# A change to a kernel

A Trainium2 kernel in raw Bass. Each change is traced through the code before it is run; then its result is given, and at the end why.

## The reference

~~~python
import numpy as np
import jax
import jax.numpy as jnp
def _softmax(x, axis=-1):
    return jax.nn.softmax(x, axis=axis)
def _gelu(x):
    return jax.nn.gelu(x, approximate=True)
def _silu(x):
    return jax.nn.silu(x)
def _sigmoid(x):
    return jax.nn.sigmoid(x)
def _layernorm(x, axis=-1, eps=1e-05):
    m = jnp.mean(x, axis=axis, keepdims=True)
    v = jnp.var(x, axis=axis, keepdims=True)
    return (x - m) / jnp.sqrt(v + eps)
def _scatter_add(tgt, idx, src, axis=0):
    return tgt.at[idx].add(src)
def _segment_sum(src, seg, n):
    return jax.ops.segment_sum(src, seg, n)
kernel_name = 'mk_rec_standalone_d1_rec_r8_6679c5'
def setup_inputs(seed: int=0):
    np.random.seed(seed)
    _w = jnp.asarray
    def _rec_inputs():
        import jax
        import jax.numpy as jnp
        _rk = jax.random.key(seed)
        r_x = 0.00021031 + 1.00007 * jax.random.normal(jax.random.fold_in(_rk, 1), (2048, 64, 128), jnp.float32)
        return r_x
    r_x = _rec_inputs()
    def _L0_rec_setup():
        import jax, jax.numpy as jnp
        import numpy as np
        NUM_FEATURES = 64
        _IU, _JU = np.triu_indices(NUM_FEATURES, k=1)
        key = jax.random.key(seed)
        x = jax.random.normal(key, (512, NUM_FEATURES, 128), dtype=jnp.float32)
        return {'x': x}
    _L0_rec_all = _L0_rec_setup()
    _L0_rec_in = {k: v for k, v in _L0_rec_all.items() if k in ()}
    del _L0_rec_all
    return {'r_x': r_x}
def reference(r_x):
    import jax
    import jax.numpy as jnp
    def _L0_rec_ref(x):
        import jax, jax.numpy as jnp
        import numpy as np
        NUM_FEATURES = 64
        _IU, _JU = np.triu_indices(NUM_FEATURES, k=1)
        gram = jnp.einsum('bfd,bgd->bfg', x, x)
        return gram[:, _IU, _JU]
    y = _L0_rec_ref(r_x)
    return y
_drawn_inputs = setup_inputs
def setup_inputs(seed=0):
    import zlib
    import numpy as np
    out = dict(_drawn_inputs(seed))
    spreads = {}
    factors = {}
    for name, (base, spread) in spreads.items():
        noise = np.random.default_rng([zlib.crc32(name.encode()), seed]).standard_normal(out[name].shape)
        drawn = base * np.exp(spread * noise) if base else spread * noise
        out[name] = jnp.asarray(drawn.astype(out[name].dtype))
    for name, factor in factors.items():
        out[name] = (out[name] * factor).astype(out[name].dtype)
    return out
~~~

## The kernel

This version passes the check below.

~~~python
def build(nc, x, out):
    import concourse.bass as bass
    import concourse.mybir as mybir
    from contextlib import ExitStack
    fp32 = mybir.dt.float32
    ALU = mybir.AluOpType
    P = 128
    BLK = 32
    B, F, D = x.shape
    NOUT = out.shape[1]
    HF = F // 2
    FPP = 8
    UB = P * FPP // F
    HP = P // 2
    UNITS = B // UB
    PAIRS = UB // 2
    GU = BLK // PAIRS
    GROUPS = UNITS // GU
    SG = 2
    SU = SG * GU
    STORES = GROUPS // SG
    XS, TS, XTS, GS, QS = 8, 4, 4, 4, 2
    BODY = QS * SU
    TURNS = UNITS // BODY
    BG = BODY // GU
    PBODY = 2 * GU
    STEP = TS // 2
    PTURNS = UNITS // PBODY
    assert BODY % XS == BODY % XTS == PBODY % XS == PBODY % XTS == PBODY % GS == 2 * PBODY % TS == 0
    assert PBODY % STEP == 0
    assert UNITS == TURNS * BODY == PTURNS * PBODY
    N0 = sum(F - 1 - i for i in range(HF))
    N1 = NOUT - N0
    SQ = HF * F + HF
    UPPER = [(0, i, 2) for i in range(0, HF - 2, 2)] + [(0, HF - 2, 1), (0, HF - 1, 1)]
    LOWER = [(1, i, 2) for i in range(0, HF - 2, 2)] + [(1, HF - 2, 1)]
    BOTH = [piece for pair in zip(UPPER, LOWER) for piece in pair] + [UPPER[-1]]
    NP = len(BOTH)
    STORE_AT = SU - 2
    x_units = x.rearrange("(u b) (g t) d -> u (b g) (t d)", b=UB, t=FPP)
    out_stores = out.rearrange("(s g b h) n -> s h b g n", g=SG, b=BLK, h=2)
    with ExitStack() as ctx:
        def sb(name, shape):
            return ctx.enter_context(nc.sbuf_tensor(name, shape, fp32))
        def sem(name):
            return ctx.enter_context(nc.semaphore(name))
        x_sb = sb("x_sb", [P, XS, FPP * D])
        xt_sb = sb("xt_sb", [P, XTS, UB * F])
        gram_sb = sb("gram_sb", [P, 2, F, BLK])
        square = sb("square", [P, QS, SG, SQ])
        upper = sb("upper", [P, QS, SG, N0])
        lower = sb("lower", [P, QS, SG, N1])
        ident = sb("ident", [P, P])
        xt_ps = ctx.enter_context(nc.psum_tensor("xt_ps", [P, TS, FPP, HP], fp32))
        gram_ps = ctx.enter_context(nc.psum_tensor("gram_ps", [P, GS, F, PAIRS], fp32))
        ident_zeroed = sem("ident_zeroed")
        ident_ready = sem("ident_ready")
        padded = sem("padded")
        loaded = [sem(f"loaded{s}") for s in range(XS)]
        begun = sem("begun")
        transposed = sem("transposed")
        moved = sem("moved")
        grams = sem("grams")
        evicted = sem("evicted")
        swapped = sem("swapped")
        packed = sem("packed")
        packed_up = sem("packed_up")
        packed_low = sem("packed_low")
        stored = [sem(f"stored{s}") for s in range(QS)]
        block = ctx.enter_context(nc.Block())
        def known(turn):
            return isinstance(turn, int)
        def turns(eng, body):
            body(0)
            with eng.Fori(1, TURNS) as turn:
                body(turn)
        def store_half(eng, turn, s, g0, g1, half):
            p0, rows, cols = ((0, upper, slice(0, N0)), (HF, lower, slice(N0, NOUT)))[half]
            for h in range(2):
                q0 = h * F + p0
                eng.dma_start(out_stores[turn * QS + s, h, :, g0:g1, cols],
                              rows[q0:q0 + BLK, s, g0:g1, :]).then_inc(stored[s], 16)
        def pack(eng, copy, done, before, s, g0, g1, pieces, apart):
            for n, (half, i, count) in enumerate(pieces):
                rows, j0 = ((upper, 0), (lower, HF))[half]
                if before is not None:
                    eng.wait_ge(done, before + n - apart + 1)
                elif n >= apart:
                    eng.wait_ge(done, n - apart + 1)
                width = F - 1 - j0 - i
                at = sum(F - 1 - j0 - r for r in range(i))
                start = (s * SG + g0) * SQ + (j0 + i + 1) * HF + i
                src = bass.AP(square[:, :, :, :].tensor, start,
                              [[QS * SG * SQ, P], [SQ, g1 - g0], [HF + 1, count], [HF, width]])
                dst = rows[:, s, g0:g1, at:at + count * width].rearrange("p a (r j) -> p a r j", r=count)
                copy(dst, src).then_inc(done, 1)
        @block.gpsimd
        def _(pool):
            nc.gpsimd.memset(ident[:, :], 0.0).then_inc(ident_zeroed, 1)
            pool.wait_ge(ident_zeroed, 1)
            nc.gpsimd.affine_select(out=ident[:, :], in_=ident[:, :], compare_op=ALU.not_equal, fill=1.0,
                                    base=0, pattern=[[-1, P]], channel_multiplier=1).then_inc(ident_ready, 1)
            pool.wait_ge(padded, 1)
            for n in range(STORES - 1):
                turn, s = n // QS, n % QS
                pool.wait_ge(swapped, (n + 1) * SG)
                if turn > 0:
                    pool.wait_ge(stored[s], turn * 64)
                pack(pool, nc.gpsimd.tensor_copy, packed, n * NP if n else None, s, 0, SG, BOTH, 2)
            pool.wait_ge(swapped, GROUPS - 1)
            pool.wait_ge(stored[QS - 1], (TURNS - 1) * 64)
            pack(pool, nc.gpsimd.tensor_copy, packed, (STORES - 1) * NP, QS - 1, 0, SG - 1, BOTH, 2)
        @block.sync
        def _(sp):
            def body(turn):
                for k in range(BODY):
                    if not (known(turn) and k < XS):
                        sp.wait_ge(transposed, 2 * (turn * BODY + k - XS + 1))
                    sp.dma_start(x_sb[:, k % XS, :], x_units[turn * BODY + k]).then_inc(loaded[k % XS], 16)
            turns(sp, body)
            t, s = TURNS - 1, QS - 1
            sp.wait_ge(packed, (STORES - 1) * NP)
            for half in range(2):
                store_half(sp, t, s - 1, 0, SG, half)
            sp.wait_ge(packed, STORES * NP)
            for half in range(2):
                store_half(sp, t, s, 0, SG - 1, half)
            sp.wait_ge(packed_low, len(LOWER))
            store_half(sp, t, s, SG - 1, SG, 1)
            sp.wait_ge(packed_up, len(UPPER))
            store_half(sp, t, s, SG - 1, SG, 0)
            for s in range(QS):
                sp.wait_ge(stored[s], 64 * (TURNS + (s == QS - 1)))
        @block.tensor
        def _(pe):
            def transpose_unit(turn, k):
                pe.wait_ge(loaded[k % XS], 16 * (turn * (PBODY // XS) + k // XS + 1))
                if not (known(turn) and turn * 2 * PBODY + 2 * k < TS):
                    pe.wait_ge(moved, turn * 2 * PBODY + 2 * k + 2 - TS)
                pe.sem_inc(begun, 1)
                for t in range(FPP):
                    for half in range(2):
                        p0 = half * HP
                        last = nc.tensor.transpose(xt_ps[:, (2 * k + half) % TS, t, :],
                                                   x_sb[p0:p0 + HP, k % XS, t * D:(t + 1) * D],
                                                   ident[p0:p0 + HP, p0:p0 + HP])
                        if t == FPP - 1:
                            last.then_inc(transposed, 1)
            def gram_unit(turn, k):
                pe.wait_ge(moved, 2 * (turn * PBODY + k + 1))
                if not (known(turn) and turn * PBODY + k < GS):
                    pe.wait_ge(evicted, turn * PBODY + k - GS + 1)
                for m in range(PAIRS):
                    for h in range(2):
                        xb = xt_sb[:, k % XTS, (2 * m + h) * F:(2 * m + h + 1) * F]
                        last = nc.tensor.matmul(gram_ps[h * F:(h + 1) * F, k % GS, :, m], xb, xb,
                                                start=True, stop=True)
                last.then_inc(grams, 1)
            def body(turn):
                for k0 in range(0, PBODY, STEP):
                    for k in range(k0, k0 + STEP):
                        transpose_unit(turn, k)
                    if not (known(turn) and turn * PBODY + k0 < STEP):
                        for k in range(k0 - STEP, k0):
                            gram_unit(turn, k)
            pe.wait_ge(ident_ready, 1)
            body(0)
            with pe.Fori(1, PTURNS) as turn:
                body(turn)
            for k in range(PBODY - STEP, PBODY):
                gram_unit(PTURNS - 1, k)
        @block.scalar
        def _(act):
            def move_half(turn, k, half):
                act.wait_ge(transposed, 2 * (turn * BODY + k) + half + 1)
                if half == 0 and not (known(turn) and turn * BODY + k < XTS):
                    act.wait_ge(grams, turn * BODY + k - XTS + 1)
                dst = xt_sb[:, k % XTS, half * HP * FPP:(half + 1) * HP * FPP].rearrange("d (c t) -> d c t", t=FPP)
                nc.scalar.copy(dst, xt_ps[:, (2 * k + half) % TS, :, :].rearrange("d t c -> d c t")).then_inc(moved, 1)
            def store(turn, s):
                act.wait_ge(packed, (turn * QS + s + 1) * NP)
                for half in range(2):
                    store_half(act, turn, s, 0, SG, half)
            def body(turn):
                for k in range(BODY):
                    for half in range(2):
                        move_half(turn, k, half)
                    if k % SU == STORE_AT and not (known(turn) and turn == 0):
                        store(turn - 1, k // SU)
            turns(act, body)
            act.wait_ge(padded, 1)
            act.wait_ge(swapped, GROUPS)
            act.wait_ge(stored[QS - 1], (TURNS - 1) * 64)
            pack(act, nc.scalar.copy, packed_low, None, QS - 1, SG - 1, SG, LOWER, 1)
        @block.vector
        def _(dve):
            nc.vector.memset(square[:, :, :, HF * F:SQ], 0.0).then_inc(padded, 1)
            def evict_unit(turn, k):
                dve.wait_ge(grams, turn * BODY + k + 1)
                g = k // GU
                if k % GU == 0 and not (known(turn) and turn * BG + g < 2):
                    dve.wait_ge(swapped, turn * BG + g - 1)
                m = k % GU * PAIRS
                nc.vector.tensor_copy(gram_sb[:, g % 2, :, m:m + PAIRS], gram_ps[:, k % GS, :, :]).then_inc(evicted, 1)
            def swap_group(turn, g):
                for u in range(GU):
                    evict_unit(turn, g * GU + u)
                dve.wait_ge(evicted, (turn * BG + g + 1) * GU)
                s, a = g // SG, g % SG
                if a == 0 and not (known(turn) and turn == 0):
                    dve.wait_ge(packed, (turn * QS + s - QS + 1) * NP)
                nc.vector.transpose(square[:, s, a, 0:HF * F].rearrange("p (j i) -> p j i", j=F),
                                    gram_sb[:, g % 2, :, :]).then_inc(swapped, 1)
            def body(turn):
                for g in range(BG):
                    swap_group(turn, g)
            body(0)
            with dve.Fori(1, TURNS) as turn:
                body(turn)
            dve.wait_ge(padded, 1)
            dve.wait_ge(swapped, GROUPS)
            dve.wait_ge(stored[QS - 1], (TURNS - 1) * 64)
            pack(dve, nc.vector.tensor_copy, packed_up, None, QS - 1, SG - 1, SG, UPPER, 1)
_IN = "r_x"
def kernel(**inputs):
    import numpy as np
    import concourse.bacc as bacc
    from concourse import mybir
    from concourse.bass_utils import run_bass_kernel_spmd
    a = np.ascontiguousarray(inputs[_IN])
    batches, features, _ = a.shape
    nc = bacc.Bacc("TRN2", target_bir_lowering=False, num_devices=1)
    x = nc.dram_tensor("x", a.shape, mybir.dt.float32, kind="ExternalInput").ap()
    out = nc.dram_tensor("out", (batches, features * (features - 1) // 2), mybir.dt.float32,
                         kind="ExternalOutput").ap()
    build(nc, x, out)
    r = run_bass_kernel_spmd(nc, [{"x": a}], core_ids=[0])
    return r.results[0]["out"]
~~~

## The check

Each version is built for the chip and then run in the instruction-level simulator with its race detector on. The run must end, and the outputs must be finite and agree with the reference within bounds. A version can fail by a data race, a semaphore race, a deadlock, NaN or inf, wrong values, a read of memory that it has not written, or a refusal by the build. The simulator fills memory that was never written with NaN and refuses most reads of bytes that still belong to an earlier tile. The race detector takes semaphore waits and drains, with what follows from them, as order. Queue order serves between TensorE's matmuls and transposes, except in the row-tile case below; on another engine it does not order a compute instruction's write after an earlier compute instruction's read, whatever the distance. It also counts as data races, when nothing orders them, two engines on one PSUM bank and 32-partition quadrant, reads included; two matmuls from different row tiles of one tiling mode into one bank and quadrant; and two Pool instructions in which different Q7 cores both read or both write the same 16 partitions, the cores being counted from each operand's start partition. A wait on an engine's compute instruction covers its earlier compute instructions. Most reads of SBUF or PSUM bytes last written under another tensor's name are refused, padding included.

## Change 1, to the kernel above

~~~diff
--- before.py
+++ after.py
@@ -19,11 +19,11 @@
     SG = 2
     SU = SG * GU
     STORES = GROUPS // SG
-    XS, TS, XTS, GS, QS = 8, 4, 4, 4, 2
+    XS, TS, XTS, GS, QS = 16, 4, 4, 4, 2
     BODY = QS * SU
     TURNS = UNITS // BODY
     BG = BODY // GU
-    PBODY = 2 * GU
+    PBODY = 4 * GU
     STEP = TS // 2
     PTURNS = UNITS // PBODY
     assert BODY % XS == BODY % XTS == PBODY % XS == PBODY % XTS == PBODY % GS == 2 * PBODY % TS == 0
@@ -112,16 +112,24 @@
             pack(pool, nc.gpsimd.tensor_copy, packed, (STORES - 1) * NP, QS - 1, 0, SG - 1, BOTH, 2)
         @block.sync
         def _(sp):
+            def store(turn, s):
+                sp.wait_ge(packed, (turn * QS + s + 1) * NP)
+                for half in range(2):
+                    store_half(sp, turn, s, 0, SG, half)
             def body(turn):
                 for k in range(BODY):
                     if not (known(turn) and k < XS):
                         sp.wait_ge(transposed, 2 * (turn * BODY + k - XS + 1))
                     sp.dma_start(x_sb[:, k % XS, :], x_units[turn * BODY + k]).then_inc(loaded[k % XS], 16)
-            turns(sp, body)
+                    if k % SU == STORE_AT and not (known(turn) and turn < 2):
+                        store(turn - 2, k // SU)
+            body(0)
+            body(1)
+            with sp.Fori(2, TURNS) as turn:
+                body(turn)
             t, s = TURNS - 1, QS - 1
-            sp.wait_ge(packed, (STORES - 1) * NP)
-            for half in range(2):
-                store_half(sp, t, s - 1, 0, SG, half)
+            for n in range(STORES - 4, STORES - 1):
+                store(n // QS, n % QS)
             sp.wait_ge(packed, STORES * NP)
             for half in range(2):
                 store_half(sp, t, s, 0, SG - 1, half)
@@ -177,16 +185,10 @@
                     act.wait_ge(grams, turn * BODY + k - XTS + 1)
                 dst = xt_sb[:, k % XTS, half * HP * FPP:(half + 1) * HP * FPP].rearrange("d (c t) -> d c t", t=FPP)
                 nc.scalar.copy(dst, xt_ps[:, (2 * k + half) % TS, :, :].rearrange("d t c -> d c t")).then_inc(moved, 1)
-            def store(turn, s):
-                act.wait_ge(packed, (turn * QS + s + 1) * NP)
-                for half in range(2):
-                    store_half(act, turn, s, 0, SG, half)
             def body(turn):
                 for k in range(BODY):
                     for half in range(2):
                         move_half(turn, k, half)
-                    if k % SU == STORE_AT and not (known(turn) and turn == 0):
-                        store(turn - 1, k // SU)
             turns(act, body)
             act.wait_ge(padded, 1)
             act.wait_ge(swapped, GROUPS)
~~~

### Trace

1. Hunks in order.
   - Constants: `XS` goes 8→16 (`x_sb` slots, `loaded` semaphores) and `PBODY` goes 8→16, so `PTURNS` goes 16→8.
   - `sync`: gains `store`, which reads `upper`/`lower`, waits on `packed` and increments `stored`. It is called at k=6 and k=14 for `turn - 2`. Turns 0 and 1 are peeled, with `Fori(2, TURNS)` after them.
   - `sync` tail: the single store of slot `s - 1` becomes a loop over stores 12..14.
   - `scalar`: `store` and its call are removed, and with them the wait on `packed`.

2. Constants: UB=16, UNITS=128, PAIRS=8, GU=4, GROUPS=32, SU=8, STORES=16, BODY=16, TURNS=8, STEP=2. UPPER has 15+2=17 pieces and LOWER 15+1=16, so NP=33. All asserts hold: 16%16, 16%4, 32%4 and 16%2 are 0, and 8*16=128.

3. Space. `x_sb` 65536, `xt_sb` 16384, `gram_sb` 16384, `square` 4*2080*4=33280, `upper` 4*1520*4=24320, `lower` 4*496*4=7936 and `ident` 512 make 164352 bytes. The Trainium skill's SBUF page gives about 208 KiB (212992) usable per partition, so it fits. PSUM is unchanged: `xt_ps` 4 banks, `gram_ps` 4 banks. Named semaphores are 12 + 16 + 2 = 30.

4. Do `loaded` and the ring of 16 agree? SP fills slot k in each turn, one load per slot per turn. PE waits `16 * (turn * (PBODY // XS) + k // XS + 1)` = 16*(turn+1): 16 for unit 0, 64 for unit 48 (turn 3, k=0), 128 for unit 127. These are exactly the full counts of the loads of that slot. Two loads never share an in-flight semaphore, because the next load into a slot waits for the transposes of the previous occupant, which waited for its load.

5. Reuse of `x_sb`. The wait is `transposed >= 2 * (turn * BODY + k - XS + 1)`. In turn 0 all k<16 skip it and the slots are fresh. Unit 16 waits for 2, which are unit 0's two increments. Unit 127 waits for 224, which is unit 111's. The second increment sits on the last transpose of a unit, and the TensorE page says matmuls complete in program order, so all reads of that slot are finished.

6. PE body of 16. In turn 0, k0=0 skips grams and k0=2 runs `gram_unit(0,0)` and (0,1). In turn 1, k0=0 calls k=-2 and -1, i.e. units 14 and 15. The slot -2%4=2 equals 14%4, `moved` waits for 2*15=30, and `evicted` waits for 16-2-4+1=11; all are right for unit 14. The tail covers units 126 and 127. The transposing slot `(2k+half)%4` repeats with period 2 units, and the wait `moved >= 32*turn+2k-2` is the emptying of the previous two slots. At turn 1, k=0 it is 30, i.e. units 0..14 moved, so slots 0 and 1 (used by unit 14) are free. Reuse stays within the same half, hence the same row tile.

7. Are all stores issued exactly once? Turns 2..7 issue store turns 0..5, i.e. n=0..11. The tail gives n=12, 13, 14, then n=15 in its three parts. In the loop the row index is (turn-2)*2+s, spanning 0..11, in bounds. `stored[0]` ends at 8*64=512. `stored[1]` ends at 7*64 (n=1..13) + 64 + 64 = 576 = 64*(8+1). These are the closing waits.

8. Data order of a store. `sp.wait_ge(packed, (turn * QS + s + 1) * NP)`: for n=0 it is 33, for n=11 it is 396, for n=14 it is 495. Each is Pool's last increment for that store. Does every earlier piece have to be complete? The check takes a wait on an engine's compute instruction as covering its earlier compute instructions, and Pool's own waits in `pack` hold it two pieces apart. The overwrite of `upper`/`lower` slot s is held by `pool.wait_ge(stored[s], turn * 64)`: n=2 waits for 64, which only n=0's four DMAs can supply, since store 2 needs pack 2. No partial counts mix.

9. Suspicion: SP now holds loads behind `packed`, and stores lag by two turns. Can this close a cycle?
   Store m is issued after the load of unit 8(m+4)+6. That load needs 8m+23 units transposed. Before store m, Pool can finish pack m+1 and blocks at pack m+2 on `stored`. DVE then blocks only at `dve.wait_ge(packed, ...)` of store m+4's first group, after evicting units up to 8m+35. Transposing 8m+23 units needs far less evicted than that. So SP reaches the store.

10. SP's wait inside store m: pack m needs `swapped` 2(m+1), i.e. units up to 8m+7, all loaded long ago (8m+38 is already issued). It also needs store m-2, issued earlier on SP. First trip: body(2), k=6 loads unit 38 with `transposed >= 46`, 23 units. DVE can go to unit 35 before needing pack 2, which waits for store 0; that one issues next, with `packed >= 33` reachable.
   Middle trip: turn 4, k=14 loads unit 78 after 63 transposed units, then store(2,1), n=5. DVE's block is at store 9, unit 75, so there is room.
   Last trip: turn 7, k=14 loads unit 126 with 111 units transposed, then store n=11. DVE's block is store 15's first group (unit 123), which needs pack 13, which needs store 11. No cycle.

11. Tail. Store 12 waits for pack 12, which needs store 10, issued at turn 7, k=6. Pack 14 waits for `stored[0] >= 448`, met by store 12. Store 13 waits for pack 13, needing store 11. The last Pool pack and both final packs on ACT and DVE wait for `stored[1] >= 448`, met by store 13. SP issues it before waiting for `STORES * NP`=528, `packed_low` 16 and `packed_up` 17. All are reachable.

12. Those final packs: can an increment of store 15 satisfy their `stored[1] >= 448` early? Its first part comes only after `packed` 528, whose Pool pieces follow Pool's own wait for 448. So 448 is made up of n=1..13 alone.

13. Removed block on ACT: its `packed` wait served only the stores it issued. The moves have their own waits on `transposed` and `grams`, and the final ACT pack has `padded`, `swapped` and `stored`. The scalar copy operands are untouched. The store DMAs go SBUF to DRAM, legal from SP, with 32 partitions and contiguous row runs, far under 65,535 descriptors per engine.

14. Weighing: no race, bounds or space fault was found. The riskiest new access is SP's lagged store gating Pool's overwrite of `upper`/`lower`. It is closed by `pool.wait_ge(stored[s], turn * 64)`, and the possible cycle closes with at least 12 units of slack. The forecast is a pass; the residual doubt is the build's handling of the `turn - 2` expression in SP's loop, where the unchanged form used `turn - 1`.

Verdict before the run: it passes the check (chance of passing: 93 in 100).

### Result

The version failed with a data race.

~~~text
RaceCondition: Single-core race (core 0)
WRITE(x_sb) without proper synchronization with prior op READ(x_sb) which is PE instruction #1, but this WRITE is only synchronized with PE instructions through #0. The current op is SDMA packets on HWDGE queue of SP (qSPDynamicHW) engines 0,1,2,3,4,5,6,7,8,9,10,11,12,13,14,15 (#16 on engine 0).
Prior Instruction I-1460 :  PE Matmult out=[dt.float32@xt_ps_set:[[2048, 128], [1, 64]]] in=[dt.float32@ident_set:[[128, 64], [1, 64]], dt.float32@x_sb_set:[[16384, 64], [1, 128]]] start_tensor_calc=True stop_tensor_calc=True is_transpose=True tile_size=(64, 128) tile_position=(0, 0) 
Current Instruction I-1160 :  SP DMACopy out=[dt.float32@x_sb_set:[[16384, 128], [1, 1024]]] in=[dt.float32@x_set+2097152:[[1024, 128], [1, 1024]]] queue=qSPDynamicHW mode=Copy oob_is_err=True cce_op=AluOpType.bypass single_packet=False ant_dge_precooked=True  update:S[loaded0]+=16
~~~

## Trying a fix

The message names SP's load at `x_set+2097152`, 16 times 128*1024 elements, so unit 16 into slot 0. The prior read, PE instruction #1, is a transpose from `x_sb`; the load is ordered with PE only through #0. Unit 16 belongs to `body(1)`, which the change peeled. There `known(turn)` is true, and with `XS` and `BODY` both 16 `k < XS` always holds. So `if not (known(turn) and k < XS):` drops the waits of units 16 to 31, not only 0 to 15; step 5 assumed that unit 16 waits for 2. The added `body(1)` set it off. The guard must compare the unit number, so that only fresh slots skip. The other engines peel only turn 0, and the PE and ACT guards already use unit or half-unit numbers.

~~~diff
--- before.py
+++ after.py
@@ -119,5 +119,5 @@
             def body(turn):
                 for k in range(BODY):
-                    if not (known(turn) and k < XS):
+                    if not (known(turn) and turn * BODY + k < XS):
                         sp.wait_ge(transposed, 2 * (turn * BODY + k - XS + 1))
                     sp.dma_start(x_sb[:, k % XS, :], x_units[turn * BODY + k]).then_inc(loaded[k % XS], 16)
~~~

Units 16 to 31 now wait for `transposed` counts 2 to 32, so each load follows both halves of its slot's previous occupant; `loaded` gets its order back too. No tile or semaphore count changes. The restored waits could close a cycle: store 0 follows the load of unit 38, which needs 46 increments, or 23 units, while DVE can evict through unit 35 first. That leaves room. A second fault hidden in the moved stores is the remaining risk. Chance of passing: 93 in 100.

The patched version passed the check.

The run confirms that the guard was the fault and that the restored waits close no cycle in the simulator; the patched version was not run on a chip. The patch cures it: units 16 to 31 wait again, and the 16-slot ring and the moved stores stay. "The other engines peel only turn 0" is false of Pool, which unrolls `for n in range(STORES - 1)`. No other printed guard needs mending.

## Why change 1 failed

The check takes semaphore waits and drains, with what follows from them, as order, and in turn 1 SP's write into a used `x_sb` slot has no other link to PE's reads of that slot. Before the change only turn 0 was an integer on SP, and `Fori(1, TURNS)` passed a register value, so every later trip kept its waits.

A chip would be exposed too (not run): no wait holds the load of unit 16 until PE has read unit 0 from the slot, and by the Trainium skill's DMA page, two DMAs in flight on one semaphore can satisfy a wait before the first has landed.

The trace in hindsight. Step 5 went wrong. It wrote "Unit 16 waits for 2", reading the wait's formula without evaluating its guard in turn 1. Step 1 had already recorded that turns 0 and 1 were peeled; putting turn=1, k=0 into `known(turn) and k < XS` would have shown it.

Step 4's "Two loads never share an in-flight semaphore" leaned on that missing wait and does not hold for units 0 to 31, where the two loads of each slot can be in flight together. Step 14's "no race" falls with it, and its residual doubt pointed at `turn - 2`, which the patched version keeps and passes with.

The counts of steps 9 and 10 concern turns from 2 on, where the waits are present, and they hold.

To carry over. When a change peels another trip of a loop into a Python integer, evaluate every `known(turn)` guard at that integer; one that tests only the index within the trip skips the later peeled trip's waits too, wherever that test holds, though the slots may already be in use.
